# A change to a kernel

A Trainium2 kernel in raw Bass. Each change is traced through the code before it is run; then its result is given, and at the end why.

## The inputs

From the reference program:

~~~python
kernel_name = 'mk_flamingo_gated_d2_seqx_r8_46c3a9'
~~~

The reference program's inputs, by name, type and shape:

~~~text
x: float32 [16, 128, 256]
ctx_2048: float32 [16, 128, 256]
mask_Bx1x2048_fk1: float32 [16, 1, 256]
g_xattn: float32 [2]
g_ffn: float32 [2]
L0_xattn_Wq: float32 [128, 128]
L0_xattn_bq: float32 [128]
L0_xattn_Wk: float32 [128, 128]
L0_xattn_bk: float32 [128]
L0_xattn_Wv: float32 [128, 128]
L0_xattn_bv: float32 [128]
L0_ffn_gate_w: float32 [1024, 256]
L0_ffn_gate_b: float32 [1024]
L0_ffn_val_w: float32 [1024, 256]
L0_ffn_val_b: float32 [1024]
L0_ffn_out_w: float32 [256, 1024]
L0_ffn_out_b: float32 [256]
L1_xattn_q_w: float32 [256, 2048]
L1_xattn_q_b: float32 [2048]
L1_xattn_k_w: float32 [256, 2048]
L1_xattn_k_b: float32 [2048]
L1_xattn_v_w: float32 [256, 2048]
L1_xattn_v_b: float32 [2048]
L1_xattn_ki_w: float32 [256, 2048]
L1_xattn_ki_b: float32 [2048]
L1_xattn_vi_w: float32 [256, 2048]
L1_xattn_vi_b: float32 [2048]
L1_xattn_o_w: float32 [2048, 256]
L1_xattn_o_b: float32 [256]
L1_xattn_nq_s: float32 [2048]
L1_xattn_nkt_s: float32 [2048]
L1_xattn_nki_s: float32 [2048]
L1_ffn_positions: int32 [2, 128]
L1_ffn_ln1_w: float32 [256]
L1_ffn_ln2_w: float32 [256]
L1_ffn_q_w: float32 [3072, 256]
L1_ffn_kv_w: float32 [4160, 256]
L1_ffn_o_w: float32 [256, 2048]
L1_ffn_gate_w: float32 [16, 256]
L1_ffn_w1: float32 [16, 352, 256]
L1_ffn_w2: float32 [16, 256, 176]
L1_ffn_sh_gu_w: float32 [704, 256]
L1_ffn_sh_down_w: float32 [256, 352]
~~~

## The kernel

This version passes the check below. Parts that the changes do not touch are left out, as marked.

~~~python
import numpy as np
from contextlib import ExitStack
import concourse.bass as bass
from concourse import mybir
from concourse.bass import ds
F32 = mybir.dt.float32
F32R = mybir.dt.float32r
BF16 = mybir.dt.bfloat16
ALU = mybir.AluOpType
ACT = mybir.ActivationFunctionType
AX = mybir.AxisListType
P = 128
BATCHES, TOKENS, DIM = 16, 128, 256
# ... lines 14 to 19 left out
A_ROOT = float(A_HD) ** 0.5
# ... lines 21 to 33 left out
    def sem(self, name):
        self.sems.append(self.nc.alloc_semaphore(f"{self.tag}_{name}"))
        return self.sems[-1]
def after(eng, sem, value):
    if not (isinstance(value, int) and value <= 0):
        eng.wait_ge(sem, value)
# ... lines 40 to 89 left out
def attend_channels(nc, res, io, gate, work):
    x_sb, ident = res["x"], res["ident"]
    with ExitStack() as stack:
# ... lines 93 to 129 left out
        early = prob[0:4, :, :, :].rearrange("p a t n -> p (a t n)")
# ... lines 131 to 134 left out
        add = s.sb("add", [P, DIM])
# ... lines 136 to 141 left out
        ld_x, ld_c, ld_m = ([s.sem(f"{n}{k}") for k in range(2)] for n in ("ld_x", "ld_c", "ld_m"))
# ... lines 143 to 232 left out
        with nc.Block() as block:
            @block.sync
            def _(sp):
# ... lines 236 to 241 left out
                sp.dma_start(g[:, :], gate.broadcast_to([P, 1])).then_inc(ld_g, 16)
# ... lines 243 to 248 left out
                sp.dma_start(ctx_sb[:, rest, :], io["ctx"][rest].rearrange("b p n -> p b n")).then_inc(ld_c[1], 16)
                sp.dma_start(tm[:, rest, :].rearrange("p b n -> p (b n)"),
                             io["mask"][:, FIRST * DIM:].broadcast_to([P, (BATCHES - FIRST) * DIM])).then_inc(ld_m[1], 16)
# ... lines 252 to 282 left out
            def _(pool):
# ... lines 284 to 291 left out
                def centre_c(b):
                    pool.wait_ge(ld_m[b >= FIRST], 16)
                    pool.wait_ge(ld_c[b >= FIRST], 16)
# ... lines 295 to 345 left out
            def _(act):
# ... lines 347 to 350 left out
                act.dma_start(tm[:, lo, :].rearrange("p b n -> p (b n)"),
                              io["mask"][:, 0:FIRST * DIM].broadcast_to([P, FIRST * DIM])).then_inc(ld_m[0], 16)
                act.dma_start(ctx_sb[:, lo, :], io["ctx"][lo].rearrange("b p n -> p b n")).then_inc(ld_c[0], 16)
                act.wait_ge(ld_e, 32)
                act.activation(mhi[:, :], mraw[:, :], ACT.Copy).then_inc(m_hi, 1)
                act.wait_ge(ld_w, 16 * 4)
                act.activation(wh[:, :], wraw[:, :], ACT.Copy).then_inc(w_hi, 1)
                act.wait_ge(ld_b, 16)
                act.activation(bhi[:, :], braw[:, :], ACT.Copy).then_inc(b_hi, 1)
                def normal_x(b):
                    act.wait_ge(nbias_ready, 2 if b >= FIRST else 1)
                    after(act, xm_ready, b - 1)
                    act.activation(xn[:, b % 2, :], x_sb[:, b, :], ACT.Identity, scale=rstd[:, b:b + 1],
# ... lines 364 to 369 left out
                def round_piece(b, kind, part):
# ... lines 371 to 376 left out
                    act.activation(hi[:, part, :, :], proj[bank_of(b, kind, part)][:, :, :], ACT.Copy).then_inc(hi_s, 1)
                def read_v(b):
# ... lines 379 to 381 left out
                    act.activation(vT[:, b % A_BUFS, :, :, 0:A_HD],
                                   proj[bank_of(b, "v", 0)][:, :, 0:P].rearrange("p t (h d) -> p t h d", h=A_HEADS),
                                   ACT.Copy).then_inc(v_ready, 1)
                def read_maxima(b):
# ... lines 386 to 389 left out
                    act.activation(mT[:, b % 2, :], s1[use % S1_BANKS][0:A_HEADS, 0, :], ACT.Copy, scale=-1.0)\
                        .then_inc(mT_ready, 1)
                def gated_mask(b):
                    act.wait_ge(ld_m[b >= FIRST], 16)
                    after(act, x_done, 3 * (b - 2) + 2)
                    act.activation(tgm[:, b % 2, :], tm[:, b, :], ACT.Copy, scale=tg[:, 0:1]).then_inc(tgm_ready, 1)
                def exponential(w):
# ... lines 397 to 401 left out
                    act.activation(prob[:, w % PR, :, :], s2_bank(w)[:, :, :], ACT.Exp, scale=1.0 / A_ROOT)\
                        .then_inc(prob_ready, 1)
                def copy_out(b, half):
# ... lines 405 to 407 left out
                    act.activation(osb[:, b % 2, 2 * half:2 * half + 2, :], out_bank(b, half)[:, :, :], ACT.Copy)\
# ... lines 409 to 631 left out
def bit_linear_ffn(nc, res, gate_w, val_w, out_w, bias, bias_part, out_b, gate, blank_rows, work):
# ... lines 633 to 638 left out
    with ExitStack() as stack:
# ... lines 640 to 718 left out
        with nc.Block() as block:
            @block.sync
            def _(sp):
# ... lines 722 to 725 left out
                sp.dma_start(g[:, :], gate.broadcast_to([P, 1])).then_inc(ld_b, 16)
                sp.dma_start(obb[:, :], out_b.broadcast_to([P, DIM])).then_inc(ld_b, 16)
# ... lines 728 to 769 left out
            def _(act):
# ... lines 771 to 774 left out
                def split_scale(k):
                    a, b = PARTS[k]
                    act.wait_ge(sx_ready, k + 1)
                    act.activation(sparts[k][:, 0, :].bitcast(F32R), sx[:, a:b], ACT.Copy).then_inc(s_hi, 1)
                def scale_rows(k):
# ... lines 780 to 782 left out
                    act.activation(srow[0:3, P * a:P * b], sraw[:, P * a:P * b], ACT.Copy).then_inc(srow_ready, 1)
                def turned_scale(k):
                    a, b = PARTS[k]
                    act.wait_ge(sT_psum, k + 1)
                    act.activation(sT[k][:, :], o_ps[0][0:2 * (b - a), 0:P], ACT.Copy).then_inc(sT_ready, 1)
                def scaled_weights(k):
                    act.wait_ge(rgw_ready, k + 1)
                    act.wait_ge(consts_ready, 4)
                    act.activation(tmp[:, k, :], raw[:, k, :], ACT.Identity, scale=rgw[:, k:k + 1], bias=back[:, 0:1])\
                        .then_inc(rounded, 1)
                def negated_bias(k):
                    act.wait_ge(coef_ready, k + 1)
                    act.activation(bneg[:, k, :], braw[:, k, :], ACT.Copy, scale=bcoef[:, k:k + 1]).then_inc(bneg_ready, 1)
                def rounded_x(n):
# ... lines 797 to 799 left out
                    act.activation(xr[:, n % 2, :], xn[:, n, :], ACT.Identity, scale=sx[:, n:n + 1], bias=back[:, 0:1])\
                        .then_inc(xr_ready, 1)
                def turned_x(n):
                    act.wait_ge(xT_psum, n + 1)
                    after(act, v_psum, 2 * (n - 2))
                    act.activation(xqT[:, n % 3, :, :], xT_ps[:, :, :], ACT.Copy).then_inc(xT_ready, 1)
                def silu(n, c):
# ... lines 807 to 810 left out
                    act.activation(gs[:, HALF * c:HALF * c + HALF], gv[c][:, :], ACT.Silu, scale=sc[:, 0, n:n + 1])\
                        .then_inc(silu_ready, 1)
                def rounded_h(n, c):
# ... lines 814 to 816 left out
                    act.activation(hr[:, cols], h[:, n % 2, cols], ACT.Identity, scale=gh[:, 2:3], bias=back[:, 0:1])\
                        .then_inc(hr_ready, 1)
                def turned_h(n):
                    act.wait_ge(hT_psum, n + 1)
                    after(act, o_psum, n)
                    act.activation(hqT[:, :, :], hT_ps[:, :, :], ACT.Copy).then_inc(hT_ready, 1)
                def gram_high(i):
                    act.wait_ge(gram_psum, i + 1)
                    act.activation(work.high(i // KT, i % KT), g_bank[i][:, 0:GW], ACT.Copy).then_inc(gram_hi, 1)
# ... lines 826 to 843 left out
                act.activation(obt[:, :], obb[:, :], ACT.Copy, scale=tg[:, 0:1]).then_inc(obt_ready, 1)
# ... lines 845 to 1121 left out
GB = 4
GROUPS = BATCHES // GB
# ... lines 1124 to 1128 left out
def prepare_text_free(nc, work, x_sb, ident, xn, ctx_sb, own_T, image_T, rqs, nrqs, ob, g, loads, fetch):
    with ExitStack() as stack:
# ... lines 1131 to 1150 left out
        ld_c, ld_b = loads
# ... lines 1152 to 1165 left out
        with nc.Block() as block:
# ... lines 1167 to 1209 left out
            def _(act):
                def high_context(q):
                    cols = slice(SPAN * q, SPAN * q + SPAN)
                    act.activation(image_T[:, q, 0, :, :], raw[:, :, cols], ACT.Copy).then_inc(c_hi, 1)
                def normal_x(n):
                    act.wait_ge(nbias_ready, 1 if n < FIRST else 2)
                    act.activation(xn[:, n, 0:DIM], x_sb[:, n, :], ACT.Identity, scale=rstd[:, n:n + 1],
                                   bias=nbias[:, n:n + 1]).then_inc(xn_ready, 1)
                def high_x(m):
                    act.wait_ge(turned_psum, m + 1)
                    act.activation(pair_of(own_T, m, 0), turned[m % 2][:, :, :, :].rearrange("p k b t -> p k (b t)"), ACT.Copy)\
# ... lines 1221 to 1238 left out
                for b in range(BATCHES):
                    act.wait_ge(b_psum, b + 1)
                    act.activation(rkb[:, b, :], b_ps[b % 2][:, :], ACT.Copy).then_inc(rkb_ready, 1)
# ... lines 1242 to 1292 left out
            def _(dve):
# ... lines 1294 to 1311 left out
                def squares(w, b):
                    n = nth(w, b)
                    t = (ctx_sb, xn)[w]
                    if n == 0:
                        dve.wait_ge(ld_c, 16)
# ... lines 1317 to 1369 left out
                dve.tensor_scalar(rqs[:, :], rr[:, QUERIES, :], float(HD) ** -0.5, None, ALU.mult).then_inc(rq_ready, 1)
                dve.tensor_scalar(nrqs[:, :], rr[:, QUERIES, :], -float(HD) ** -0.5, None, ALU.mult).then_inc(rq_ready, 1)
# ... lines 1372 to 1375 left out
EXPERTS, EXPERT_HID, SHARED_HID, TOPK = 16, 176, 352, 4
QHD = 192
# ... lines 1378 to 1416 left out
class QuadWeights:
# ... lines 1418 to 1424 left out
    def load_qk(self, sp, layer, i):
        c = ds(i * 4 * HD, 4 * HD)
        for k in range(2):
            sp.dma_start(self.qk[:, k, :, :], self.w[layer][k][:, :, c]).then_inc(self.ld_qk, 16)
            if layer == 0:
                sp.dma_start(self.knorm[:, k, :], self.key_norm[k][:, c].broadcast_to([P, 4 * HD]))\
# ... lines 1431 to 1439 left out
def attend_tokens(nc, x_sb, ident, image_T, own_T, first, cols, gate, work, rqs, nrqs, ln1, before, early):
    QC = 4 * HD
    scale = float(QHD) ** -0.5
    with ExitStack() as stack:
# ... lines 1444 to 1453 left out
        spare = work.weights[1][:, :, :].rearrange("p h c -> p (h c)")
        prob, pT = (spare[:, 2 * GT * k:2 * GT * k + 2 * GT].rearrange("p (n b t) -> p n b t", n=2, b=GB)
# ... lines 1456 to 1559 left out
        with nc.Block() as block:
            @block.sync
            def _(sp):
                sp.dma_start(allb[:, :, :], cols).then_inc(ld_b, 16)
                sp.dma_start(g[:, :], gate.broadcast_to([P, 1])).then_inc(ld_b, 16)
                sp.dma_start(wb, ln1.broadcast_to([P, DIM])).then_inc(ld_n, 16)
# ... lines 1566 to 1597 left out
                sp.dma_start(early.ln2[:, :], early.ln2_w.broadcast_to([P, DIM])).then_inc(ld_n, 16)
# ... lines 1599 to 1602 left out
            def _(act):
                act.wait_ge(ld_b, 32)
                act.activation(tg[:, :], g[:, :], ACT.Tanh).then_inc(tanh_ready, 1)
                def split_qk(layer, i, h):
# ... lines 1607 to 1613 left out
                    act.activation(wqkv_h[:, 0:2, :, c], raw_qk[:, :, :, c], ACT.Copy).then_inc(wqk_hi, 1)
                def split_v(layer, i):
# ... lines 1616 to 1618 left out
                    act.activation(wqkv_h[:, 2, :, :], raw_vo[:, :].rearrange("p (k c) -> p k c", k=KT), ACT.Copy)\
                        .then_inc(wv_hi, 1)
                def split_o(layer, i, h):
# ... lines 1622 to 1627 left out
                    act.activation(wo_h[:, h, :], raw_vo[:, DIM * h:DIM * h + DIM], ACT.Copy).then_inc(wo_hi, 1)
                def copy_k(t, layer, k):
# ... lines 1630 to 1632 left out
                    if layer == 0:
                        ins = act.activation(o, i_, ACT.Identity, bias=bqk[:, 1, k % 4:k % 4 + 1])
                    else:
                        ins = act.activation(o, i_, ACT.Copy)
                    ins.then_inc(k_ready, 1)
                def exponentials(t, layer, k):
                    g_, p = k // 4, k % 2
                    act.wait_ge(nb_ready, t + 1)
                    for b in range(GB):
                        r = GB * g_ + b
                        ins = act.activation(prob[:, p, b, :], prob[:, p, b, :], ACT.Exp, bias=nb[:, p, b:b + 1],
                                             scale=row_scale[layer][:, r:r + 1], accum_out=sums[:, p, b:b + 1])
                    ins.then_inc(exp_ready, 1)
                def copy_pT(t, k):
                    act.wait_ge(pT_psum, t + 1)
                    after(act, oT_psum, t - 1)
                    act.activation(pT[:, k % 2, :, :], pT_ps[:, :, :], ACT.Copy).then_inc(pT_ready, 1)
                def round_oT(t, layer, k):
                    act.wait_ge(oT_psum, t + 1)
                    after(act, acc_psum, t - 1)
                    if layer == 0:
                        ins = act.activation(oT_h[:, k % 2, :, :], oT_ps[:, :, :], ACT.Identity,
                                             bias=bv[:, k % 4:k % 4 + 1])
                    else:
                        ins = act.activation(oT_h[:, k % 2, :, :], oT_ps[:, :, :], ACT.Copy)
                    ins.then_inc(oT_hi, 1)
                def centre(g_):
                    act.wait_ge(nbias_ready, g_ + 1)
                    act.wait_ge(saved, 16 * (g_ + 1))
                    for b in range(GB):
                        n = GB * g_ + b
                        act.activation(x_sb[:, n, :], x_sb[:, n, :], ACT.Identity, scale=rstd[:, b:b + 1],
                                       bias=nbias[:, b:b + 1]).then_inc(ln_ready, 1)
                def high_x(m):
                    act.wait_ge(turned_psum, m + 1)
                    act.activation(pair_of(own_T, m % 8, 0), turned.rearrange("p k b t -> p k (b t)"), ACT.Copy)\
                        .then_inc(x_hi, 1)
                def high_shared(n):
                    if n == 0:
# ... lines 1672 to 1674 left out
                        act.activation(early.gw[:, :, 0, :], early.raw_g[:, :, :], ACT.Copy).then_inc(gw_hi, 1)
                    act.activation(early.half_gu(early.gu_h, n), early.half_gu(early.raw_gu, n), ACT.Copy).then_inc(gu_hi, 1)
                def high_expert(n):
                    act.activation(early.expert(EARLY_EXPERTS[n], 0), early.raw_w[n][:, :], ACT.Copy).then_inc(e_hi, 1)
# ... lines 1679 to 1716 left out
            def _(pool):
                pool.memset(half[:, :], -0.5).then_inc(blank, 1)
                pool.memset(evens[:, 0, :], scale).then_inc(blank, 1)
                pool.memset(evens[:, 1, :], -scale).then_inc(blank, 1)
                pool.memset(causal, 0.0).then_inc(blank, 1)
                pool.wait_ge(blank, 4)
                pool.affine_select(out=causal, in_=causal, compare_op=ALU.is_ge, fill=-1.0e9 / scale, base=0,
# ... lines 1724 to 1759 left out
                def body(layer, i):
                    for k in range(16):
# ... lines 1762 to 1771 left out
                        pool.tensor_tensor(prob[:, k % 2, :, :], prob[:, k % 2, :, :],
                                           rsum[:, k % 2, :].unsqueeze(2).broadcast_to([P, GB, TOKENS]), ALU.mult)\
# ... lines 1774 to 1909 left out
            def _(dve):
# ... lines 1911 to 1917 left out
                def scale_k(i, h):
# ... lines 1919 to 1921 left out
                    for n in range(2):
                        for kt in range(KT):
                            ins = dve.tensor_tensor(raw_qk[:, 1, kt, c], raw_qk[:, 1, kt, c], knorm[:, n, c], ALU.mult)
                            if n == 0:
                                ins.then_inc(half_scaled, 1)
                        if n == 0:
                            dve.wait_ge(half_scaled, i * 8 + 2 * h + 2)
                    ins.then_inc(kw_scaled, 1)
                def split_qk(layer, i, h):
                    dve.wait_ge(wqk_hi, (i + QUADS * layer) * 4 + h + 1)
                    c = slice(HD * h, HD * h + HD)
                    for kt in range(KT):
                        ins = dve.tensor_tensor(wqkv_l[:, 0:2, kt, c], raw_qk[:, :, kt, c],
                                                wqkv_h[:, 0:2, kt, c].bitcast(F32), ALU.subtract)
                    ins.then_inc(wqk_lo, 1)
# ... lines 1937 to 1950 left out
                def copy_q(t, layer, k):
                    dve.wait_ge(qk_psum, 2 * t + 1)
                    after(dve, s_psum, t - 1)
                    if layer == 0:
                        ins = dve.tensor_scalar(qk[:, k % 2, 0, :], qk_ps[0][:, :], bqk[:, 0, k % 4:k % 4 + 1], None,
                                                ALU.add)
                    else:
                        ins = dve.tensor_copy(qk[:, k % 2, 0, :], qk_ps[0][:, :])
                    ins.then_inc(q_ready, 1)
# ... lines 1960 to 1978 left out
                def rest_oT(t, layer, k):
                    dve.wait_ge(oT_hi, t + 1)
                    o, i_, hi = oT_l[:, k % 2, :, :], oT_ps[:, :, :], oT_h[:, k % 2, :, :].bitcast(F32)
                    if layer == 0:
                        ins = dve.scalar_tensor_tensor(o, i_, bv[:, k % 4:k % 4 + 1], hi, ALU.add, ALU.subtract)
                    else:
                        ins = dve.tensor_tensor(o, i_, hi, ALU.subtract)
                    ins.then_inc(oT_lo, 1)
# ... lines 1987 to 2097 left out
def token_attentions(nc, res, work, ctx_in, w, cols, key_norm, out_b, gate, ln1, before, early):
    x_sb, ident = res["x"], res["ident"]
    with ExitStack() as stack:
# ... lines 2101 to 2106 left out
        first = QuadWeights(nc, stack, "cw", w, key_norm)
        with ExitStack() as inner:
# ... lines 2109 to 2113 left out
            loads = ld_c, ld_b = i.sem("ld_c"), i.sem("ld_b")
            def fetch(sp):
                sp.dma_start(ctx_sb[:, :, 0:DIM], ctx_in.rearrange("b p n -> p b n")).then_inc(ld_c, 16)
                sp.dma_start(ob[:, :], out_b.broadcast_to([P, DIM])).then_inc(ld_b, 16)
                sp.dma_start(g[:, :], gate.broadcast_to([P, 1])).then_inc(ld_b, 16)
# ... lines 2119 to 2121 left out
PAIRS_ALL = BATCHES * TOKENS * TOPK
# ... lines 2123 to 2128 left out
TABLE = 80
# ... lines 2130 to 2133 left out
LOWERED = 9
class ExpertWeights:
    def __init__(self, nc, stack, w, w2):
# ... lines 2137 to 2143 left out
        self.etab = s.sb("etab", [P, 2, TABLE], mybir.dt.int32)
        self.pick = s.sb("pick", [P, TABLE, EXPERTS], BF16)
        self.loose = s.sb("loose", [P, X_LOOSE * ROW])
        self.ids = s.sb("ids", [P, TABLE], mybir.dt.int32)
        self.dest = s.sb("dest", [P, TABLE], mybir.dt.int32)
# ... lines 2149 to 2170 left out
    def split_hi(self, act, early, n):
        act.wait_ge(self.ld_e[n % RAW_BUFS], 16 * (n // RAW_BUFS + 1))
        act.activation(early.expert(LATER_EXPERTS[n], 0), self.raw[:, n % RAW_BUFS, :], ACT.Copy).then_inc(self.w_hi, 1)
    def split_lo(self, eng, early, n):
        e = LATER_EXPERTS[n]
        eng.wait_ge(self.w_hi, n + 1)
        eng.tensor_tensor(early.expert(e, 1), self.raw[:, n % RAW_BUFS, :], early.expert(e, 0).bitcast(F32), ALU.subtract)\
           .then_inc(self.w_lo if n < LOWERED else self.w_last, 1)
def sort_and_share(nc, x_sb, ident, first, early, down_w, consts, gate, slots, filled):
    PAD = EXPERTS + 4
    DEEP = 8
# ... lines 2182 to 2191 left out
    with ExitStack() as stack:
        s = Scope(nc, stack, "e")
        cons = s.sb("cons", [P, P + BATCHES * TOPK])
        steps = s.sb("steps", [P, EXPERTS * EXPERTS + 3 * TABLE + P])
        g = s.sb("g", [P, 1])
        spare = s.sb("spare", [P, DIM])
        stats = s.sb("stats", [P, GB, 6])
        mv = s.sb("mv", [P, GB, 2])
        var = s.sb("var", [P, GB])
        half = s.sb("half", [P, GB])
        rstd = s.sb("rstd", [P, GB])
        logits = spare[:, :].rearrange("p (b e) -> p b e", b=BATCHES)
        mx = s.sb("mx", [P, BATCHES])
        sh = s.sb("sh", [P, BATCHES, EXPERTS])
        e = s.sb("e", [P, BATCHES, PAD])
        top = s.sb("top", [P, BATCHES, 8])
        rep = s.sb("rep", [P, BATCHES, PAD])
        den = s.sb("den", [P, BATCHES])
        rden = s.sb("rden", [P, BATCHES])
        sel = s.sb("sel", [P, BATCHES, EXPERTS])
        chosen = s.sb("chosen", [P, BATCHES, EXPERTS], BF16)
        tri = s.sb("tri", [P, P], BF16)
        ones = s.sb("ones", [P, P], BF16)
        count = s.sb("count", [P, EXPERTS])
        stairs = s.sb("stairs", [P, EXPERTS, EXPERTS])
        ends = s.sb("ends", [P, EXPERTS])
        base = s.sb("base", [P, EXPERTS])
        place = sh
        first4 = s.sb("first4", [P, BATCHES, 8])
        tile_of = s.sb("tile_of", [P, BATCHES, TOPK])
        lane_of = s.sb("lane_of", [P, BATCHES, TOPK])
        lanes_end, names_end = DEEP * TOPK * P // 2, DEEP * TOPK * (P + TABLE) // 2
        in_lane = first.loose[:, 0:lanes_end].bitcast(BF16).rearrange("p (n k c) -> p n k c", n=DEEP, k=TOPK)
        named = first.loose[:, lanes_end:names_end].bitcast(BF16).rearrange("p (n k c) -> p n k c", n=DEEP, k=TOPK)
        in_tile = [a.bitcast(BF16)[:, 0:TOPK * TABLE].rearrange("p (k c) -> p k c", k=TOPK)
                   for a in (spare[:, :], stairs[:, :, :].rearrange("p a b -> p (a b)"))]
        wanted = sel[:, :, :].rearrange("p b e -> p (b e)")[:, 0:2 * TABLE].rearrange("p (v c) -> p v c", v=2)
        passed = s.sb("passed", [P, TABLE, EXPERTS + 1], BF16)
        owner = s.sb("owner", [1, TABLE])
        due = s.sb("due", [1, PLANES, Y_BUFS])
        g_ps = [s.ps(f"g{k}", [P, GT]) for k in range(2)]
        u_ps = [s.ps(f"u{k}", [P, GT]) for k in range(2)]
        l_ps = s.ps("l", [P, BATCHES, 2, EXPERTS])
        c_ps = s.ps("c", [P, 2 * BATCHES, EXPERTS])
        acc = s.ps("acc", [P, GB, DIM])
# ... lines 2237 to 2242 stand in the diff
        half_set, own_stats, var_ready, rstd_ready = (s.sem(n) for n in ("half_set", "own_stats", "var_ready",
                                                                         "rstd_ready"))
        xn_ready, turned_psum, x_hi, x_lo = s.sem("xn_ready"), s.sem("turned_psum"), s.sem("x_hi"), s.sem("x_lo")
        l_psum = s.sem("l_psum")
        consts_set, own, shifted, exp_ready = s.sem("consts_set"), s.sem("own"), s.sem("shifted"), s.sem("exp_ready")
        tanh_ready, tri_ready, chosen_ready = s.sem("tanh_ready"), s.sem("tri_ready"), s.sem("chosen_ready")
        c_psum, n_psum = s.sem("c_psum"), s.sem("n_psum")
        meta_ready, d_hi, d_lo = s.sem("meta_ready"), s.sem("d_hi"), s.sem("d_lo")
        lane_ready, named_ready = s.sem("lane_ready"), s.sem("named_ready")
        tile_ready = s.sem("tile_ready")
# ... lines 2253 to 2259 stand in the diff
        LAST_DOWN = 2 * KT * SHARED_HID
        def width(j):
            return min(SH_ROWS, SHARED_HID - SH_ROWS * j)
        def room(eng, n):
            if n in FREE:
                eng.wait_ge(u_psum, SH_TILES * FREE[n])
        with nc.Block() as block:
            @block.sync
            def _(sp):
                sp.dma_start(early.raw_d[:, :], down_w).then_inc(ld_s, 16)
                sp.dma_start(cons[:, :], consts[:, 0:P + BATCHES * TOPK]).then_inc(ld_c, 16)
                sp.dma_start(steps[:, :], consts[:, P + BATCHES * TOPK:]).then_inc(ld_c, 16)
                sp.dma_start(g[:, :], gate.broadcast_to([P, 1])).then_inc(ld_t, 16)
                for n in range(RAW_BUFS):
                    first.load(sp, n)
                sp.wait_ge(meta_ready, 1)
                sp.wait_ge(xn_ready, GB)
                sp.dma_start(slots[1:1 + BATCHES * TOKENS, :].rearrange("(g p b) c -> p g b c", g=GROUPS, b=GB),
                             rows[:, :, :].rearrange("p (g b) c -> p g b c", b=GB))\
                    .then_inc(rows_stored, 16)
                for n in range(RAW_BUFS, len(LATER_EXPERTS)):
                    sp.wait_ge(first.w_lo, n - RAW_BUFS + 1)
                    first.load(sp, n)
                sp.wait_ge(u_psum, UNITS_S)
                sp.dma_start(first.down[:, 0:LAST_DOWN], first.w2[:, 0:LAST_DOWN]).then_inc(first.ld_d, 16)
                sp.wait_ge(acc_psum, UNITS_S)
                sp.wait_ge(hid_lo, UNITS_S)
                sp.wait_ge(d_lo, 1)
                sp.dma_start(first.down[:, LAST_DOWN:], first.w2[:, LAST_DOWN:]).then_inc(first.ld_d, 16)
            @block.gpsimd
            def _(pool):
                pool.memset(half[:, :], -0.5).then_inc(half_set, 1)
                pool.memset(e[:, :, EXPERTS:PAD], -1.0).then_inc(consts_set, 1)
                pool.memset(ones[:, :], 1.0).then_inc(consts_set, 1)
                pool.wait_ge(half_set, 1)
                pool.wait_ge(var_ready, 1)
# ... lines 2296 to 2302 stand in the diff
                pool.wait_ge(turned_psum, len(TURNS))
                pool.wait_ge(ids_ready, 1)
                for k in range(X_EARLY):
                    first.gather(pool, slots, k, IN_FLIGHT)
            @block.tensor
            def _(pe):
                def turn(i):
                    m = TURNS[i]
                    if i >= 2:
                        pe.wait_ge(xn_ready, 2 * (i - 1))
                    for b in range(2):
                        for k in range(KT):
                            mm = pe.transpose(turned[m][:, k, b, :], rows[:, 2 * m + b, P * k:P * k + P], ident[:, :])
                    mm.then_inc(turned_psum, 1)
                def score(m):
                    after(pe, x_lo, m - TURNS[0] + 1)
                    for b in range(2 * m, 2 * m + 2):
                        tok = slice(P * (b % GB), P * (b % GB) + P)
                        for k in range(KT):
                            pe.matmul(l_ps[:, b, :, :], xT[:, b // GB, 0, k, tok], gw[:, k, :, :], start=(k == 0), stop=False)
                            mm = pe.matmul(l_ps[:, b, :, :], xT[:, b // GB, 1, k, tok], gw[:, k, :, :], start=False,
                                           stop=(k == KT - 1))
                    if m == PAIRS - 1:
                        mm.then_inc(l_psum, 1)
                def tally():
                    pe.wait_ge(tri_ready, 1)
                    pe.wait_ge(consts_set, 4)
                    pe.wait_ge(chosen_ready, 1)
                    for b in range(BATCHES):
# ... lines 2332 to 2335 left out
                    for b in range(BATCHES - 1):
                        left = BATCHES - 1 - b
                        mm = pe.matmul(c_ps[:, b + 1:BATCHES, :], ones[:, :],
                                       chosen[:, b:b + 1, :].broadcast_to([P, left, EXPERTS]), start=False,
                                       stop=(b == BATCHES - 2), skip_group_check=True)
                    mm.then_inc(c_psum, 1)
                def find(b):
                    pe.wait_ge(lane_ready, b + 1)
                    pe.wait_ge(named_ready, b + 1)
                    for k in range(TOPK):
                        mm = pe.matmul(f_ps, in_lane[:, b % DEEP, k, :], named[:, b % DEEP, k, :],
                                       start=(b == 0 and k == 0), stop=(b == BATCHES - 1 and k == TOPK - 1),
                                       skip_group_check=True)
                    mm.then_inc(found_psum, 1)
# ... lines 2350 to 2387 left out
                turn(3)
                for m in TURNS:
                    score(m)
                for t in range(1, UNITS_S + 2):
                    if t < UNITS_S:
                        gates_and_values(t)
                    if LOCATE < t <= LOCATE + GROUPS:
                        find(GB * (t - LOCATE - 1))
                        find(GB * (t - LOCATE - 1) + 1)
                    if t >= 2:
                        down(t - 2)
                    if LOCATE < t <= LOCATE + GROUPS:
                        find(GB * (t - LOCATE - 1) + 2)
                        find(GB * (t - LOCATE - 1) + 3)
                    if t == TALLY - 1:
                        tally()
            @block.scalar
            def _(act):
                def high_x(i):
                    m = TURNS[i]
                    act.wait_ge(turned_psum, i + 1)
                    act.activation(pair_of(xT, m, 0), turned[m].rearrange("p k b t -> p k (b t)"), ACT.Copy).then_inc(x_hi, 1)
                def gates(t):
                    r = slice(0, width(t % SH_TILES))
                    act.wait_ge(g_psum, t + 1)
                    after(act, hid_lo, t - 1)
                    act.activation(silu[r, t % 2, :], g_ps[t % 2][r, :], ACT.Silu).then_inc(silu_ready, 1)
                def round_hid(t):
                    r = slice(0, width(t % SH_TILES))
                    act.wait_ge(hid_ready, t + 1)
                    after(act, acc_psum, t - 1)
                    act.activation(hid_h[r, t % 2, :], hid[r, t % 2, :], ACT.Copy).then_inc(hid_hi, 1)
                def name(b):
                    act.wait_ge(tile_ready, b + 1)
                    after(act, found_psum, b - DEEP + 1)
                    for k in range(TOPK):
                        c = P + b + BATCHES * k
                        ins = act.activation(named[:, b % DEEP, k, :], in_tile[b % 2][:, k, :], ACT.Copy, scale=cons[:, c:c + 1])
                    ins.then_inc(named_ready, 1)
                high_x(0)
                high_x(1)
                gates(0)
                act.wait_ge(ld_s, 16)
                act.activation(early.d_h[:, :], early.raw_d[:, :], ACT.Copy).then_inc(d_hi, 1)
                act.wait_ge(ld_c, 32)
                act.activation(tri[:, :], cons[:, 0:P], ACT.Copy).then_inc(tri_ready, 1)
                high_x(2)
                high_x(3)
                round_hid(0)
                first.split_hi(act, early, 0)
                act.wait_ge(xn_ready, GB)
                first.split_hi(act, early, 1)
                act.wait_ge(shifted, 1)
                act.activation(e[:, :, 0:EXPERTS], sh[:, :, :], ACT.Exp).then_inc(exp_ready, 1)
                act.wait_ge(ld_t, 16)
                act.activation(first.tg[:, :], g[:, :], ACT.Tanh).then_inc(tanh_ready, 1)
                for t in range(1, UNITS_S):
                    rounds = LOCATE <= t < LOCATE + GROUPS
                    gates(t)
                    if rounds:
                        name(GB * (t - LOCATE))
                        name(GB * (t - LOCATE) + 1)
                    if t >= 2:
                        round_hid(t - 1)
                    if rounds:
                        name(GB * (t - LOCATE) + 2)
                        name(GB * (t - LOCATE) + 3)
                    for n in HIGH.get(t, ()):
                        room(act, n)
                        first.split_hi(act, early, n)
                round_hid(UNITS_S - 1)
                for n in range(10, len(LATER_EXPERTS)):
                    room(act, n)
                    first.split_hi(act, early, n)
            @block.vector
            def _(dve):
                links = [0]
                def chained(ins):
                    links[0] += 1
                    ins.then_inc(own, 1)
                    dve.wait_ge(own, links[0])
                def rest_x(i):
                    m = TURNS[i]
                    dve.wait_ge(x_hi, i + 1)
                    dve.tensor_tensor(pair_of(xT, m, 1), turned[m].rearrange("p k b t -> p k (b t)"),
                                      pair_of(xT, m, 0).bitcast(F32), ALU.subtract).then_inc(x_lo, 1)
                def hidden(t):
                    p, r = t % 2, slice(0, width(t % SH_TILES))
                    dve.wait_ge(silu_ready, t + 1)
                    dve.wait_ge(u_psum, t + 1)
                    after(dve, hid_lo, t - 1)
                    dve.tensor_tensor(hid[r, p, :], silu[r, p, :], u_ps[p][r, :], ALU.mult).then_inc(hid_ready, 1)
                def rest_hid(t):
                    p, r = t % 2, slice(0, width(t % SH_TILES))
                    dve.wait_ge(hid_hi, t + 1)
                    dve.tensor_tensor(hid_l[r, p, :], hid[r, p, :], hid_h[r, p, :].bitcast(F32), ALU.subtract)\
                       .then_inc(hid_lo, 1)
                def add_group(g_):
# ... lines 2486 to 2493 stand in the diff
                def tables(k):
                    if k == 0:
                        dve.tensor_tensor(passed[:, :, 1:EXPERTS],
                                          ends[:, 0:EXPERTS - 1].unsqueeze(1).broadcast_to([P, TABLE, EXPERTS - 1]),
                                          times.unsqueeze(2).broadcast_to([P, TABLE, EXPERTS - 1]), ALU.is_le)\
                           .then_inc(table_own, 1)
                    if k == 1:
                        dve.wait_ge(table_own, 1)
                        dve.tensor_tensor(first.pick[:, :, :], passed[:, :, 0:EXPERTS], passed[:, :, 1:EXPERTS + 1],
                                          ALU.subtract).then_inc(table_own, 1)
                    if k == 2:
                        dve.tensor_reduce(owner[:, :], passed[0:1, :, 1:EXPERTS], AX.X, ALU.add).then_inc(table_own, 1)
                        dve.wait_ge(table_own, 3)
                        dve.tensor_scalar(first.etab[0:1, 0, :], owner[:, :], float(2 * W_COLS), None, ALU.mult)\
                           .then_inc(table_own, 1)
                        dve.tensor_scalar(first.etab[0:1, 1, :], owner[:, :], float(D_COLS), None, ALU.mult)\
                           .then_inc(table_own, 1)
                        last = EXPERTS - TOPK
                        for k in range(Y_BUFS):
                            dve.tensor_scalar(due[:, :, k], ends[0:1, last:EXPERTS], 1.0 / Y_BUFS,
                                              (Y_BUFS - 1 - k - (Y_BUFS - 1) / 2) / Y_BUFS, ALU.mult, ALU.add)\
                               .then_inc(table_own, 1)
                        dve.wait_ge(table_own, 5 + Y_BUFS)
                        dve.tensor_scalar(due[:, :, :], due[:, :, :], ROUND, None, ALU.add).then_inc(table_own, 1)
                        dve.wait_ge(table_own, 6 + Y_BUFS)
                        dve.tensor_scalar(first.until[:, :, :], due[:, :, :], ROUND, 16.0, ALU.subtract, ALU.mult)\
                           .then_inc(table_own, 1)
                for b in range(GB):
                    dve.bn_stats(stats[:, b, :], x_sb[:, GB * LAST + b, :]).then_inc(own_stats, 1)
# ... lines 2523 to 2544 left out
                chained(dve.tensor_copy(logits[:, :, :], l_ps[:, :, 0, :]))
                chained(dve.tensor_tensor(logits[:, :, :], logits[:, :, :], l_ps[:, :, 1, :], ALU.add))
                chained(dve.tensor_reduce(mx[:, :], logits[:, :, :], AX.X, ALU.max))
                dve.tensor_tensor(sh[:, :, :], logits[:, :, :], mx[:, :].unsqueeze(2).broadcast_to([P, BATCHES, EXPERTS]),
# ... lines 2549 to 2551 left out
                for b in range(BATCHES):
                    ins = dve.max(top[:, b, :], e[:, b, 0:EXPERTS])
                chained(ins)
                chained(dve.tensor_reduce(den[:, :], top[:, :, 0:TOPK], AX.X, ALU.add))
                chained(dve.memset(top[:, :, TOPK:8], -1.0))
                for b in range(BATCHES):
                    ins = dve.match_replace(rep[:, b, :], top[:, b, :], e[:, b, :], -2.0)
                chained(ins)
                dve.tensor_scalar(chosen[:, :, :], rep[:, :, 0:EXPERTS], -1.5, None, ALU.is_lt).then_inc(chosen_ready, 1)
                hidden(1)
                chained(dve.reciprocal(rden[:, :], den[:, :]))
                dve.wait_ge(tanh_ready, 1)
                chained(dve.tensor_scalar(rden[:, :], rden[:, :], first.tg[:, 0:1], None, ALU.mult))
                chained(dve.scalar_tensor_tensor(sel[:, :, :], rep[:, :, 0:EXPERTS], -1.5, e[:, :, 0:EXPERTS],
                                                 ALU.is_lt, ALU.mult))
                dve.tensor_tensor(rows[:, :, DIM:DIM + EXPERTS], sel[:, :, :],
                                  rden[:, :].unsqueeze(2).broadcast_to([P, BATCHES, EXPERTS]), ALU.mult)\
                   .then_inc(meta_ready, 1)
                hidden(2)
                rest_hid(1)
                dve.wait_ge(n_psum, 1)
                dve.wait_ge(ld_c, 32)
                chained(dve.tensor_scalar(count[:, :], n_ps, 1.0 / P, 63.5 / P, ALU.mult, ALU.add))
                chained(dve.tensor_scalar(count[:, :], count[:, :], ROUND, None, ALU.add))
                chained(dve.tensor_scalar(count[:, :], count[:, :], ROUND, None, ALU.subtract))
                square = steps[:, 0:EXPERTS * EXPERTS].rearrange("p (a b) -> p a b", a=EXPERTS)
                chained(dve.tensor_tensor(stairs[:, :, :], count[:, :].unsqueeze(1).broadcast_to([P, EXPERTS, EXPERTS]),
                                          square, ALU.mult))
                chained(dve.tensor_reduce(ends[:, :], stairs[:, :, :], AX.X, ALU.add))
                chained(dve.tensor_tensor(base[:, :], ends[:, :], count[:, :], ALU.subtract))
                chained(dve.tensor_scalar(base[:, :], base[:, :], float(P), 1.0, ALU.mult, ALU.add))
                dve.wait_ge(c_psum, 1)
                chained(dve.tensor_tensor(place[:, :, :], c_ps[:, 0:BATCHES, :],
                                          base[:, :].unsqueeze(1).broadcast_to([P, BATCHES, EXPERTS]), ALU.add))
                chained(dve.tensor_tensor(place[:, :, :], place[:, :, :], chosen[:, :, :], ALU.mult))
                for b in range(BATCHES):
                    ins = dve.max(first4[:, b, :], place[:, b, :])
                chained(ins)
# ... lines 2590 to 2604 stand in the diff
                                              ALU.mult, ALU.add))
                    chained(dve.tensor_scalar(wanted[:, 0, :], wanted[:, 0, :], 0.0, None, ALU.max))
                    chained(dve.tensor_scalar(wanted[:, 1, :], wanted[:, 0, :], 1.0 / PLANE, -(PLANE / 2 + 0.5) / PLANE,
                                              ALU.mult, ALU.add))
                    chained(dve.tensor_scalar(wanted[:, 1, :], wanted[:, 1, :], ROUND, None, ALU.add))
                    chained(dve.tensor_scalar(wanted[:, 1, :], wanted[:, 1, :], ROUND, 0.0, ALU.subtract, ALU.max))
                    dve.scalar_tensor_tensor(first.ids[:, :], wanted[:, 1, :], -float(PLANE), wanted[:, 0, :],
                                             ALU.mult, ALU.add).then_inc(ids_ready, 1)
                    dve.wait_ge(ids_ready, 1)
                    chained(dve.tensor_tensor(wanted[:, 1, :], wanted[:, 0, :], offset, ALU.add))
                    chained(dve.scalar_tensor_tensor(wanted[:, 1, :], wanted[:, 0, :], 0.5, wanted[:, 1, :],
                                                     ALU.is_ge, ALU.mult))
                    chained(dve.tensor_tensor(first.dest[:, :], wanted[:, 1, :], trash, ALU.add))
                for t in range(2, UNITS_S):
                    rounds = LOCATE <= t < LOCATE + GROUPS
                    if t > 2:
                        hidden(t)
                    if rounds:
                        locate(GB * (t - LOCATE))
                        locate(GB * (t - LOCATE) + 1)
                    if t > 2:
                        rest_hid(t - 1)
                    if rounds:
                        locate(GB * (t - LOCATE) + 2)
                        locate(GB * (t - LOCATE) + 3)
                    if t == LOCATE + GROUPS:
                        identify()
                    if t >= SH_TILES + 1 and t % SH_TILES == 1:
                        add_group(t // SH_TILES - 1)
                    if t >= UNITS_S - 3:
                        tables(t - UNITS_S + 3)
                rest_hid(UNITS_S - 1)
                for n in range(LOWERED, len(LATER_EXPERTS)):
                    first.split_lo(dve, early, n)
                add_group(GROUPS - 1)
                dve.wait_ge(first.w_last, len(LATER_EXPERTS) - LOWERED)
                dve.wait_ge(table_own, 7 + Y_BUFS)
                dve.wait_ge(x_added, GROUPS)
def routed_experts(nc, x_sb, ident, first, big, before, slots, results, out):
    D_BUFS = 8
    with ExitStack() as stack:
# ... lines 2646 to 2692 left out
        with nc.Block() as block:
# ... lines 2694 to 2732 left out
            def _(act):
# ... lines 2734 to 2737 left out
                def copy_y(t):
                    act.wait_ge(y_psum, t + 1)
                    after(act, sent[t % Y_BUFS], 16 * (t // Y_BUFS))
                    act.activation(ysb[:, t % Y_BUFS, :], y_ps[t % 2][:, 0:DIM], ACT.Copy).then_inc(y_copied, 1)
                def copy_h(t):
# ... lines 2743 to 2745 left out
                    act.activation(hT[:, t % 3, :, :], hT_of(t), ACT.Copy).then_inc(hT_ready, 1)
                def round_x(t):
                    act.wait_ge(xT_psum, t + 1)
                    after(act, gu_psum, t - 2)
                    act.activation(xh[:, t % 3, :, :], xT_of(t), ACT.Copy).then_inc(x_hi, 1)
# ... lines 2751 to 2759 left out
                for h, (b, w, bank) in enumerate(SUMS):
                    act.wait_ge(sum_psum, h + 1)
                    act.activation(x_sb[:, b:b + w, :].rearrange("p b c -> p (b c)"), bank[:, 0:DIM * w],
                                   ACT.Copy).then_inc(summed, 1)
            @block.tensor
            def _(pe):
# ... lines 2766 to 2771 left out
                def gates_and_values(t):
                    if t % BATCH_LOAD == 0:
                        n = min(BATCH_LOAD, NT - t)
                        for row, table, top in ((0, at_gu, 2 * W_COLS), (1, at_d, D_COLS)):
                            _, got = nc.values_load_multi_w_load_instructions(
                                first.etab[0:1, row, t:t + n], engines=(mybir.EngineType.PE,), min_val=0,
                                max_val=top * (EXPERTS - 1),
                                skip_runtime_bounds_check_because="a count of at most fifteen ends times the block width")
# ... lines 2780 to 2879 left out
        first = ExpertWeights(nc, middle, expert_w, expert_d)
# ... lines 2881 to 2889 left out
        before = nc.dram_tensor("x_before", (BATCHES, TOKENS, DIM), F32, kind="Internal").ap()
        early = EarlyExpertData(nc, io["d_gate_w"], io["d_gu_w"], io["d_expert_w"], io["d_ln2"])
# ... lines 2892 to 2902 left out
def lay_out(inputs):
# ... lines 2904 to 2971 left out
    k_, b_, l_ = np.meshgrid(np.arange(TOPK), np.arange(BATCHES), np.arange(P), indexing="ij")
    place = PLANE * k_ + GT * (b_ // GB) + GB * l_ + b_ % GB
    label = (2.0 ** (place // P) * (1 + place % P / P)).reshape(BATCHES * TOPK, P).T
    tiles = np.arange(TABLE)
    spill = PLANES * PLANE + P * (tiles % Y_BUFS)[None, :] + lane[:, None]
    steps = np.concatenate([np.tril(np.ones((EXPERTS, EXPERTS), np.float32)).ravel(),
                            np.arange(TABLE, dtype=np.float32), lane + 1])
    out["d_consts"] = np.concatenate([below, label, np.tile(steps, (P, 1)),
# ... lines 2980 to 2993 left out
~~~

## The check

Each version is built for the chip and then run in the instruction-level simulator with its race detector on. The run must end, and the outputs must be finite and agree with the reference within bounds. A version can fail by a data race, a semaphore race, a deadlock, NaN or inf, wrong values, a read of memory that it has not written, or a refusal by the build. The simulator fills memory that was never written with NaN and refuses most reads of bytes that still belong to an earlier tile.

## Change 1, to the kernel above

~~~diff
--- before.py
+++ after.py
@@ -2237,6 +2237,8 @@
         turned = {m: a.rearrange("p (k b t) -> p k b t", k=KT, b=2)
                   for m, a in zip(TURNS, (g_ps[1][:, :], u_ps[1][:, :], acc[:, 0:2, :].rearrange("p b c -> p (b c)"),
                                           acc[:, 2:4, :].rearrange("p b c -> p (b c)")))}
+        squared = EXPERTS * EXPERTS
+        times = steps[:, squared:squared + TABLE]
         n_ps = l_ps[:, 0, 0, :]
         f_ps = l_ps[:, :, :, :].rearrange("p b a e -> p (b a e)")[:, 0:TABLE]
         ld_c, ld_t, ld_s = s.sem("ld_c"), s.sem("ld_t"), s.sem("ld_s")
@@ -2253,7 +2255,7 @@
         found_psum, ids_ready, rows_stored = s.sem("found_psum"), s.sem("ids_ready"), s.sem("rows_stored")
         g_psum, u_psum, silu_ready, hid_ready = s.sem("g_psum"), s.sem("u_psum"), s.sem("silu_ready"), s.sem("hid_ready")
         hid_hi, hid_lo, acc_psum, x_added = s.sem("hid_hi"), s.sem("hid_lo"), s.sem("acc_psum"), s.sem("x_added")
-        table_own = s.sem("table_own")
+        table_own, placed = s.sem("table_own"), s.sem("placed")
         TALLY, LOCATE = 3, 3
         FREE = {6: 1, 7: 2, 8: 2, 9: 3, 10: GROUPS, 11: GROUPS, 12: GROUPS}
         HIGH = {2: (2, 3), 3: (4, 5), 4: (6,), 7: (7,), 8: (8,), 10: (9,)}
@@ -2296,7 +2298,16 @@
                 pool.tensor_tensor(rstd[:, :], var[:, :], half[:, :], ALU.pow).then_inc(rstd_ready, 1)
                 pool.memset(passed[:, :, 0:1], 1.0).then_inc(consts_set, 1)
                 pool.memset(passed[:, :, EXPERTS:EXPERTS + 1], 0.0).then_inc(consts_set, 1)
-                for n in range(LOWERED):
+                for n in range(6):
+                    first.split_lo(pool, early, n)
+                pool.wait_ge(ld_c, 32)
+                pool.wait_ge(placed, 1)
+                for b in range(BATCHES):
+                    after(pool, named_ready, b - 1)
+                    pool.tensor_tensor(in_tile[b % 2], tile_of[:, b, :].unsqueeze(2).broadcast_to([P, TOPK, TABLE]),
+                                       times.unsqueeze(1).broadcast_to([P, TOPK, TABLE]), ALU.is_equal)\
+                        .then_inc(tile_ready, 1)
+                for n in range(6, LOWERED):
                     first.split_lo(pool, early, n)
                 pool.wait_ge(filled, 16)
                 pool.wait_ge(rows_stored, 16)
@@ -2486,8 +2497,6 @@
                     dve.wait_ge(acc_psum, SH_TILES * (g_ + 1))
                     b = slice(GB * g_, GB * g_ + GB)
                     dve.tensor_tensor(x_sb[:, b, :], x_sb[:, b, :], acc[:, :, :], ALU.add).then_inc(x_added, 1)
-                squared = EXPERTS * EXPERTS
-                times = steps[:, squared:squared + TABLE]
                 lanes = steps[:, squared + TABLE:squared + TABLE + P]
                 offset = steps[:, squared + TABLE + P:squared + 2 * TABLE + P]
                 trash = steps[:, squared + 2 * TABLE + P:squared + 3 * TABLE + P]
@@ -2590,15 +2599,13 @@
                 chained(dve.tensor_scalar(tile_of[:, :, :], first4[:, :, 0:TOPK], 1.0 / P, -64.5 / P, ALU.mult, ALU.add))
                 chained(dve.tensor_scalar(tile_of[:, :, :], tile_of[:, :, :], ROUND, None, ALU.add))
                 chained(dve.tensor_scalar(tile_of[:, :, :], tile_of[:, :, :], ROUND, None, ALU.subtract))
-                chained(dve.scalar_tensor_tensor(lane_of[:, :, :], tile_of[:, :, :], -float(P), first4[:, :, 0:TOPK],
-                                                 ALU.mult, ALU.add))
+                dve.scalar_tensor_tensor(lane_of[:, :, :], tile_of[:, :, :], -float(P), first4[:, :, 0:TOPK],
+                                         ALU.mult, ALU.add).then_inc(placed, 1)
+                dve.wait_ge(placed, 1)
                 def locate(b):
                     after(dve, found_psum, b - DEEP + 1)
                     dve.tensor_tensor(in_lane[:, b % DEEP, :, :], lane_of[:, b, :].unsqueeze(2).broadcast_to([P, TOPK, P]),
                                       lanes.unsqueeze(1).broadcast_to([P, TOPK, P]), ALU.is_equal).then_inc(lane_ready, 1)
-                    after(dve, named_ready, b - 1)
-                    dve.tensor_tensor(in_tile[b % 2], tile_of[:, b, :].unsqueeze(2).broadcast_to([P, TOPK, TABLE]),
-                                      times.unsqueeze(1).broadcast_to([P, TOPK, TABLE]), ALU.is_equal).then_inc(tile_ready, 1)
                 def identify():
                     dve.wait_ge(found_psum, BATCHES)
                     chained(dve.tensor_scalar(wanted[:, 0, :], f_ps.bitcast(mybir.dt.int32), 2.0 ** -16, 1.0 - LABEL,
~~~

### Trace

1. Hunks in order.
 - Hunk 1: `squared` and `times = steps[:, squared:squared + TABLE]` move up to the setup scope, as a view of SBUF tile `steps`.
 - Hunk 2: a new semaphore `placed` beside `table_own`. `HIGH`, `LOCATE` and `FREE` stand there unchanged.
 - Hunk 3 (Pool): `for n in range(LOWERED)` with LOWERED = 9 becomes `range(6)`, then waits on `ld_c` and `placed`, then sixteen `is_equal` instructions into `in_tile[b % 2]` that increment `tile_ready`, then `range(6, LOWERED)`.
 - Hunk 4 (Vector): the old `squared` and `times` lines go.
 - Hunk 5 (Vector): the `lane_of` instruction increments `placed` in place of `own` and is followed by `dve.wait_ge(placed, 1)`. `locate` loses its `named_ready` wait and its `in_tile` write with the `tile_ready` increment.

2. Names and scope. `times` is defined before `nc.Block()`, so the closures of Pool and Vector both see it; `tables(0)` still reads `times`. EXPERTS is 16, so `squared` is 256 and the slice is columns 256 to 335 of a tile 256 + 240 + 128 = 624 wide. The remaining `lanes`, `offset` and `trash` lines use `squared` from the outer scope. Nothing is undefined.

3. Who fills `steps` before Pool reads it? Sync loads `cons` and `steps`, each with `.then_inc(ld_c, 16)`, so the full count is 32. Pool has `pool.wait_ge(ld_c, 32)` before its first read of `times`. That line closes it.

4. Is `tile_of` complete when Pool reads it? Its three writes are chained, so each has finished before Vector issues the next instruction, and `lane_of` comes after them and increments `placed` on completion. `pool.wait_ge(placed, 1)` therefore covers `tile_of`. Vector's own wait on `placed` covers `lane_of` for `locate`. Only one increment of `placed` is printed, so the value 1 has one meaning.

5. Do the new Pool writes fall on live bytes? `in_tile[0]` lies over `spare`, which held `logits`; its reader `sh` precedes `placed` through a chain (the end of that instruction is in the left-out lines 2549 to 2551, but `exp_ready` and the max instructions depend on it). `in_tile[1]` lies over `stairs`, whose reader `ends` is chained. 4 × 80 bf16 values take 640 bytes, within 1024 in either. Both are ordered before `placed`.

6. Reuse of the two `in_tile` slots. For b = 2, `after(pool, named_ready, 1)` waits until `name(0)` has read slot 0; for b = 15 it waits for 14, meaning `name(13)` has read slot 1. Batches 0 and 1 need no wait, since `after` skips values at or below zero. `name(b)` waits for `tile_ready` b + 1. The slot protocol is sound.

7. Operand legality. `tile_of`, `times` and `in_tile` are all SBUF, so the rule that GpSimd cannot touch PSUM is respected. The operands have three dimensions with zero-step broadcasts, and the output is bf16. The Trainium skill does not say which comparison ops GpSimd accepts; nothing printed refuses it.

8. Now the queue order on Pool. Instructions issue in program order, and a wait blocks everything behind it. Before `tile_ready` can rise, Pool must pass `first.split_lo(pool, early, n)` for n = 0 to 5. Each has `eng.wait_ge(self.w_hi, n + 1)`, so n = 4 needs `w_hi` ≥ 5 and n = 5 needs `w_hi` ≥ 6. The question is whether the Scalar queue delivers those before it needs `tile_ready`.

9. Scalar by hand. `w_hi` is raised only by `split_hi`, one per call.
 - Before the loop: `first.split_hi(act, early, 0)` and `(…, 1)`, giving `w_hi` = 2.
 - t = 1: `rounds` is `3 <= 1`, false; `HIGH.get(1)` is empty.
 - t = 2: `rounds` is false; `HIGH[2] = (2, 3)`, giving `w_hi` = 4.
 - t = 3: `rounds` is true, since 3 ≤ 3 < 3 + 4. The order is `gates(3)`, `name(0)`, `name(1)`, `round_hid(2)`, `name(2)`, `name(3)`, and only after these `HIGH[3] = (4, 5)`.
 So `w_hi` stays at 4 when Scalar reaches `name(0)`.

10. `name(0)` opens with `act.wait_ge(tile_ready, 1)`. The only printed increment of `tile_ready` is now in Pool's new loop, since hunk 5 removes the one in `locate`. Pool is held at `split_lo` n = 4 on `w_hi` ≥ 5. The fifth increment stands behind `name(0)` on the Scalar queue. The circle is Scalar `name(0)` → `tile_ready` from Pool → `split_lo(4)` → `w_hi` 5 from Scalar `split_hi(4)` → behind `name(0)`.

11. Can anything break it? `room` only adds waits. `split_lo` for n below LOWERED runs on Pool alone; Vector's own calls begin at 9 and come at the end. Scalar's stream is strict FIFO, as the Trainium skill's TensorE page states for ACT, DVE and GpSimd, so `split_hi(4)` cannot overtake `name(0)`. The left-out lines 2350 to 2387 belong to Tensor and raise neither semaphore in any printed use. A `w_hi` raised before this block would need another caller of `split_hi`; none is printed, and the waits `n + 1` count from zero. Before the change Vector supplied `tile_ready` independently of `w_hi`, so the cycle did not exist.

12. What else stops with it: Tensor's `find(0)` waits on `named_ready`, Vector's `rest_hid(2)` on `hid_hi`, and Sync's loads on `w_lo`. All follow from the same circle.

13. Weighing. The scopes, the `ld_c` and `placed` ordering, the slot reuse and the aliased bytes hold up. The choice of six lowered experts ahead of the tile comparisons needs `w_hi` = 6 while only four rises precede the first `name`. The circle does not depend on timing, so the forecast is a hang on every schedule, before any value can be compared.

Verdict before the run: it deadlocks (chance of passing: 3 in 100).

### Result

The version was refused by the build.

~~~text
AssertionError: tensor_tensor on nc.gpsimd: is_equal with in0 dt.float32, in1 dt.float32 and out dt.bfloat16 has no Pool-engine datapath: with a floating-point out the Pool engine runs only pow, or add, subtract and mult on floating-point inputs (neuron-cc: NCC_IBIR766 "the Pool engine only supports pow/add/subtract/mult for float TensorTensor", or NCC_IXCG966 / NCC_IXCG083 when in0 is a 32- or 64-bit integer); use nc.vector.tensor_tensor
  line 2908, in gated_layers: expert_layer(nc, res, early, io["d_down_w"], io["d_expert_w"], io["d_expert_d"], io["d_consts"], slots, results,
  line 2888, in expert_layer: sort_and_share(nc, x_sb, ident, first, early, down_w, consts, gate, slots, filled)
  line 2291, in sort_and_share: @block.gpsimd
  line 2307, in _: pool.tensor_tensor(in_tile[b % 2], tile_of[:, b, :].unsqueeze(2).broadcast_to([P, TOPK, TABLE]),
~~~

## Trying a fix

The build refuses `pool.tensor_tensor` at line 2307: `is_equal` takes fp32 `tile_of` and `times` and writes bf16 `in_tile`, while Pool's float `tensor_tensor` accepts only pow, add, subtract and mult. Hunk 3 set it off by moving the comparison from Vector. Step 7 left this legality open. A repair can keep the comparison on Pool in another instruction form: `tensor_scalar`, one per choice k, with `tile_of[:, b, k:k + 1]` as the per-partition scalar. No other printed Pool comparison has this form. Steps 9 and 10 also hold: Pool waits for `w_hi` 5 before any `tile_ready`, while `name(0)` precedes that increment. Four splits must therefore come first, with 4 and 5 after batches 0 to 3 and 6 after batches 4 to 7, as Scalar orders them.

~~~diff
--- before.py
+++ after.py
@@ -2299,14 +2299,16 @@
                 pool.memset(passed[:, :, 0:1], 1.0).then_inc(consts_set, 1)
                 pool.memset(passed[:, :, EXPERTS:EXPERTS + 1], 0.0).then_inc(consts_set, 1)
-                for n in range(6):
+                for n in range(4):
                     first.split_lo(pool, early, n)
                 pool.wait_ge(ld_c, 32)
                 pool.wait_ge(placed, 1)
                 for b in range(BATCHES):
+                    for n in {4: (4, 5), 8: (6,)}.get(b, ()):
+                        first.split_lo(pool, early, n)
                     after(pool, named_ready, b - 1)
-                    pool.tensor_tensor(in_tile[b % 2], tile_of[:, b, :].unsqueeze(2).broadcast_to([P, TOPK, TABLE]),
-                                       times.unsqueeze(1).broadcast_to([P, TOPK, TABLE]), ALU.is_equal)\
-                        .then_inc(tile_ready, 1)
-                for n in range(6, LOWERED):
+                    for k in range(TOPK):
+                        ins = pool.tensor_scalar(in_tile[b % 2][:, k, :], times, tile_of[:, b, k:k + 1], None, ALU.is_equal)
+                    ins.then_inc(tile_ready, 1)
+                for n in range(7, LOWERED):
                     first.split_lo(pool, early, n)
                 pool.wait_ge(filled, 16)
~~~

The refused form is gone, and the 64 `tensor_scalar` instructions write the same zeros and ones. Pool now asks only for `w_hi` 4 before batch 0, 6 before batch 4 and 7 before batch 8, each of which Scalar supplies after names that Pool has already fed. This interleaving also keeps `w_lo` rising for Sync's reloads. The main risk is a second refusal, of `is_equal` in Pool's `tensor_scalar`; a smaller one is the single increment after four writes. Chance of passing: 68 in 100.

The patched version passed the check.

The run confirms that Pool's `tensor_scalar` takes `is_equal` here; no run tested the hang or the interleaving alone, and the patched version was not run on a chip. The patch cures the fault and keeps the comparison on Pool. "Four splits must therefore come first" is false: by the printed order three first, with the fourth before batch 4, would also break the circle, as would moving `HIGH[3]` ahead of the names. "after names that Pool has already fed" fails for `w_hi` 4, which precedes `name(0)`.

## Why change 1 failed

The deciding rule comes from the message: with a floating-point output, Pool's `tensor_tensor` runs only pow, or add, subtract and mult on floating-point inputs, so it has no float comparison. The patched run shows that the limit goes by instruction form, since `tensor_scalar` took `is_equal`. Before the change the same comparison stood in `locate` on Vector, and that engine was its protection. The second rule rests on the printed code, for the build stopped before any wait was run: an in-order queue must not wait for an increment that stands behind a wait on output of its own that it has not yet given.

On a chip. The build refuses this version, so no program exists and nothing reaches a chip.

The trace in hindsight. Step 7 went wrong: "nothing printed refuses it." The absence of a rule was taken as leave. The step looked at memory, shapes and broadcasts and noted the bf16 output, but did not set the opcode against the float inputs and that output on Pool. The printed code gave cause for doubt: Pool's other printed `tensor_tensor` calls use `ALU.pow`, `ALU.mult` and `ALU.subtract`, while the printed float `tensor_tensor` comparison outside `locate`, with `ALU.is_le`, is issued on `dve`.

Steps 8 to 11 hold by the printed code, but their cycle was never run. Step 13 therefore ranked it wrongly as the first failure.

The patched version lacks the cycle: `range(4)` asks for no more than the four rises that precede `name(0)`, and each later split waits for a `w_hi` that Scalar can reach with the `tile_ready` counts that Pool has already given.

To carry over. When an elementwise instruction moves from Vector to Pool, check its opcode together with the input and output types against what Pool accepts for that instruction form, before tracing semaphores. A float `is_equal` in `tensor_tensor` was refused here, while `tensor_scalar` with `is_equal` was accepted. Then trace the queues all the same, since a refusal by the build can hide a cycle of waits.
